# A change to a kernel

A Trainium2 kernel in Tile for eight cores. Each change is traced through the code before it is run; then its result is given, and at the end why.

## The inputs

From the reference program:

~~~python
kernel_name = 'mk_xattn_ffn_d1_seqx_r2_c2380f'
_drawn_inputs = setup_float32
def setup_float32(seed: int=0):
    np.random.seed(seed)
    _w = jnp.asarray
    def _rec_inputs():
        import jax
        import jax.numpy as jnp
        _rk = jax.random.key(0)
        x = -0.0003929 + 0.9999 * jax.random.normal(jax.random.fold_in(_rk, 1), (8, 512, 2048), jnp.float32)
        _lenS = 512 - jax.random.randint(jax.random.fold_in(_rk, 7), (8,), 0, max(1, 512 // 4) + 1, jnp.int32)
        _lenS2 = 512 - jax.random.randint(jax.random.fold_in(_rk, 8), (8,), 0, max(1, 512 // 4) + 1, jnp.int32)
        _ctx_4096P = jax.random.normal(jax.random.fold_in(_rk, 11), (8, 16, 2048), jnp.float32)
        _ctx_4096c = jax.random.dirichlet(jax.random.fold_in(_rk, 511), 0.3 * jnp.ones((16,), jnp.float32), (8, 512))
        _ctx_4096t = jnp.einsum('bsk,bkd->bsd', _ctx_4096c, _ctx_4096P)
        _ctx_4096t = _ctx_4096t * jax.lax.rsqrt(jnp.mean(jnp.square(_ctx_4096t)) + 1e-12) * 0.953939
        ctx_4096 = 2.81802e-05 + 1.00001 * (_ctx_4096t + 0.3 * jax.random.normal(jax.random.fold_in(_rk, 611), (8, 512, 2048), jnp.float32))
        return (x, ctx_4096)
    x, ctx_4096 = _rec_inputs()
    def _L0_xattn_setup():
        import jax, jax.numpy as jnp
        import numpy as np
        EMB_DIM = 256
        HEADS = 8
        key = jax.random.key(0)
        kq, kk, kv = jax.random.split(key, 3)
        B, C, N = (8, EMB_DIM, 2048)
        q = jax.random.normal(kq, (B, C, N), dtype=jnp.float32)
        k = jax.random.normal(kk, (B, C, N), dtype=jnp.float32)
        v = jax.random.normal(kv, (B, C, N), dtype=jnp.float32)
        return {'q': q, 'k': k, 'v': v}
    _L0_xattn_all = _L0_xattn_setup()
    _L0_xattn_in = {k: v for k, v in _L0_xattn_all.items() if k in ()}
    del _L0_xattn_all
    def _L0_ffn_setup():
        import jax, jax.numpy as jnp
        import numpy as np
        LORA_SCALE = 16.0 / jnp.sqrt(16.0)
        TOP_K = 2
        key = jax.random.key(0)
        k1, k2, k3, k4 = jax.random.split(key, 4)
        B_, S, D, O, E, R = (4, 1024, 2048, 2048, 4, 16)
        x = jax.random.normal(k1, (B_, S, D), dtype=jnp.float32)
        router_w = jax.random.normal(k2, (E, D), dtype=jnp.float32) * 0.02
        A = jax.random.normal(k3, (E, R, D), dtype=jnp.float32) * 0.02
        B = jax.random.normal(k4, (O,), dtype=jnp.float32)
        B = jax.random.normal(k4, (E, O, R), dtype=jnp.float32) * 0.02
        return {'x': x, 'router_w': router_w, 'A': A, 'B': B}
    _L0_ffn_all = _L0_ffn_setup()
    _L0_ffn_in = {k: v for k, v in _L0_ffn_all.items() if k in ('router_w', 'A', 'B')}
    del _L0_ffn_all
    return {'x': x, 'ctx_4096': ctx_4096, 'L0_ffn_router_w': _L0_ffn_in['router_w'], 'L0_ffn_A': _L0_ffn_in['A'], 'L0_ffn_B': _L0_ffn_in['B']}
def setup_float32(seed=0):
    import zlib
    import numpy as np
    out = dict(_drawn_inputs(seed))
    spreads = {}
    factors = {}
    for name, (base, spread) in spreads.items():
        noise = np.random.default_rng([zlib.crc32(name.encode()), seed]).standard_normal(out[name].shape)
        drawn = base * np.exp(spread * noise) if base else spread * noise
        out[name] = jnp.asarray(drawn.astype(out[name].dtype))
    for name, factor in factors.items():
        out[name] = (out[name] * factor).astype(out[name].dtype)
    return out
def setup_inputs():
    return {k: jnp.asarray(v).astype(jnp.bfloat16) for k, v in setup_float32(0).items()}
~~~

## The kernel

This version passes the check below.

~~~python
from concourse import mybir, bass
from concourse.libnrt import PhysicalAddress, get_dma_mask_from_physical, logical_to_physical_core_id
from concourse.masks import make_identity
BF = mybir.dt.bfloat16
F32 = mybir.dt.float32
OP = mybir.AluOpType
ACT = mybir.ActivationFunctionType
AX = mybir.AxisListType
P = 128
N = 2048
NB = 16
T = 4
E, R = 4, 16
ER = E * R
KW = E + ER
EPS = 1e-5
NSEM = 3
NWARM = 40
KPE = (0,)
def input_shard_spec():
    b = ("core_a", "core_b", "hbm")
    return {"x": (b, None, None), "ctx_4096": (b, None, None)}
def kernel(tc, ins, outs):
    nc = tc.nc
    xf = ins["x"].rearrange("a (t p) n -> (a t) p n", p=P)
    cf = ins["ctx_4096"].rearrange("a (t p) n -> (a t) p n", p=P)
    of = outs[0].rearrange("b (t p) n -> (b t) p n", p=P)
    V, S, G, PE = nc.vector, nc.scalar, nc.gpsimd, nc.tensor
    with (
        tc.sbuf_pool(name="const", bufs=1) as const,
        tc.sbuf_pool(name="io", bufs=1) as io,
        tc.sbuf_pool(name="work", bufs=2) as work,
        tc.sbuf_pool(name="small", bufs=3) as small,
        tc.psum_pool(name="ps_tp", bufs=2) as ps_tp,
        tc.psum_pool(name="ps_mm", bufs=3) as ps_mm,
        tc.psum_pool(name="ps_kv", bufs=1) as ps_kv,
        tc.psum_pool(name="ps_ga", bufs=1) as ps_ga,
        tc.psum_pool(name="ps_pj", bufs=1) as ps_pj,
    ):
        I32 = mybir.dt.int32
        xt = [io.tile([P, N], BF, name=f"x{t}") for t in range(T)]
        xT = [io.tile([P, NB, P], BF, name=f"xT{t}") for t in range(T)]
        cT = [io.tile([P, NB, P], BF, name=f"cT{t}") for t in range(T)]
        ct = [None] * T
        ot = xt
        recv = [[io.tile([P, N], BF, name=f"recv{r}_{t}") if r else None for t in range(T)] for r in range(8)]
        def load_x(t):
            nc.sync.dma_start(out=xt[t][:], in_=xf[t])
        def load_c(t):
            ct[t] = work.tile([P, N], BF, name="c")
            nc.sync.dma_start(out=ct[t][:], in_=cf[t])
        def load_xT(t):
            nc.sync.dma_start_transpose(out=xT[t][:], in_=xf[t])
        def load_cT(t):
            nc.sync.dma_start_transpose(out=cT[t][:], in_=cf[t])
        nc.sync.dma_start(out=xt[0][:, 0:1024], in_=xf[0][:, 0:1024])
        nc.sync.dma_start(out=xt[0][:, 1024:2048], in_=xf[0][:, 1024:2048])
        load_c(0)
        wrow = work.tile([P, N], BF, name="ekT")
        nc.sync.dma_start(out=wrow[0:E, :], in_=ins["L0_ffn_router_w"][:, :])
        nc.sync.dma_start(out=wrow[E:KW, :], in_=ins["L0_ffn_A"].rearrange("e r n -> (e r) n"))
        load_cT(0)
        load_xT(0)
        bnat = work.tile([P, E, N // P, R], BF, name="aT4", bufs=1)
        nc.sync.dma_start(out=bnat[:], in_=ins["L0_ffn_B"].rearrange("e (p j) r -> p e j r", p=P))
        load_xT(1)
        load_x(1)
        load_c(1)
        load_cT(1)
        for t in (2, 3):
            load_xT(t)
            load_cT(t)
        for t in (2, 3):
            load_x(t)
            load_c(t)
        ident = const.tile([P, P], BF, name="ident")
        make_identity(nc, ident[:])
        mhalf = const.tile([P, 1], F32, name="mhalf")
        G.memset(mhalf[:], -0.5)
        ones = const.tile([P, P], BF, name="ones")
        G.memset(ones[:], 1.0)
        mxn = [const.tile([P, P], BF, name=f"mxn{i}") for i in range(4)]
        gmp = [const.tile([P, P], BF, name=f"gm{i}") for i in range(2)]
        for m in mxn + gmp:
            G.memset(m[:], 0.0)
        sel = const.tile([P, 8, 2, 64], BF, name="sel")
        G.tensor_copy(
            out=sel[:],
            in_=ident[:, 0:16].rearrange("p (j g) -> p j g", g=2).unsqueeze(3).to_broadcast([P, 8, 2, 64]),
        )
        ones_bd = const.tile([P, P], BF, name="ones_bd")
        G.memset(ones_bd[:], 0.0)
        G.memset(ones_bd[0:64, 0:64], 1.0)
        G.memset(ones_bd[64:128, 64:128], 1.0)
        ones2 = const.tile([P, 2], BF, name="ones2")
        G.memset(ones2[:], 0.0)
        G.memset(ones2[0:64, 0:1], 1.0)
        G.memset(ones2[64:128, 1:2], 1.0)
        invn = const.tile([P, 1], BF, name="invn")
        G.memset(invn[:], 1.0 / N)
        GW = KW + 1
        wc = const.tile([P, NB, GW], BF, name="wc")
        G.memset(wc[:, :, KW:GW], 1.0 / N)
        l8 = [const.tile([P, 8], F32, name=f"l8_{i}") for i in range(2)]
        for i in range(2):
            G.memset(l8[i][:], -3.0e38)
        bT = const.tile([P, N], BF, name="bT")
        G.memset(bT[ER:P, :], 0.0)
        sumw = const.tile([P, KW], F32, name="sumw")
        bjer = const.tile([P, NB, E, R], BF, name="bjer")
        G.tensor_copy(out=bjer[:], in_=bnat[:].rearrange("p e j r -> p j e r"))
        def warmup(n):
            wu = ps_mm.tile([P, 512], F32, name="mm")
            for i in range(n):
                PE.matmul(wu[:, 0:P], lhsT=ident[:], rhs=ident[:], start=True, stop=True)
        def weights_w():
            for h in range(2):
                wp = ps_mm.tile([P, 8, P], BF, name="mm")
                for j in range(8):
                    PE.transpose(wp[:, j, 0:KW], wrow[0:KW, (h * 8 + j) * P : (h * 8 + j + 1) * P], ident[0:KW, 0:KW])
                S.copy(wc[:, h * 8 : h * 8 + 8, 0:KW], wp[:, :, 0:KW])
        def weights_b():
            sp = ps_pj.tile([P, 512], F32, name="pj")
            for j in range(NB):
                PE.matmul(sp[:, 0:KW], lhsT=ones[:], rhs=wc[:, j, 0:KW], start=(j == 0), stop=(j == NB - 1))
            S.copy(sumw[:], sp[:, 0:KW])
            bTv = bT[:].rearrange("k (p j) -> k j p", j=NB)
            for h in range(2):
                bp = ps_mm.tile([P, 8, P], BF, name="mm")
                for j in range(8):
                    PE.transpose(bp[0:ER, j, :], bjer[:, h * 8 + j].rearrange("p e r -> p (e r)"), ident[:])
                S.copy(bTv[0:ER, h * 8 : h * 8 + 8, :], bp[0:ER])
        class St:
            pass
        def moments(ga, sx, w):
            dg = small.tile([P, P], F32, name="dg", bufs=2)
            ss = small.tile([P, 1], F32, name="ss")
            V.scalar_tensor_tensor(out=dg[:], in0=ga, scalar=1.0 / N, in1=ident[:], op0=OP.mult, op1=OP.mult, accum_out=ss[:])
            nmean = small.tile([P, 1], F32, name="nmean", bufs=5)
            V.tensor_scalar(out=nmean[:], in0=sx, scalar1=-1.0, scalar2=None, op0=OP.mult)
            V.scalar_tensor_tensor(out=w, in0=sx, scalar=nmean[:], in1=ss[:], op0=OP.mult, op1=OP.add)
            V.tensor_scalar(out=w, in0=w, scalar1=0.0, scalar2=EPS, op0=OP.max, op1=OP.add)
            return nmean
        def rsqrt(w):
            y = small.tile([P, 1], F32, name="y")
            u = small.tile([P, 1], F32, name="u")
            hw = small.tile([P, 1], F32, name="hw")
            yi = y[:].bitcast(I32)
            V.tensor_scalar(out=yi, in0=w[:].bitcast(I32), scalar1=1, scalar2=None, op0=OP.logical_shift_right)
            V.tensor_scalar(out=hw[:], in0=w[:], scalar1=-0.5, scalar2=None, op0=OP.mult)
            V.tensor_scalar(out=yi, in0=yi, scalar1=-1, scalar2=0x5F3759DF, op0=OP.mult, op1=OP.add)
            for i in range(2):
                V.scalar_tensor_tensor(out=u[:], in0=y[:], scalar=y[:], in1=hw[:], op0=OP.mult, op1=OP.mult)
                V.scalar_tensor_tensor(out=y[:], in0=u[:], scalar=1.5, in1=y[:], op0=OP.add, op1=OP.mult)
            return y
        wln = const.tile([P, T], F32, name="wln")
        rln = const.tile([P, T], F32, name="rln")
        def st_bn(d):
            x = xt[d.t]
            st = small.tile([P, 4, V.BN_STATS_DIM], F32, name="st", bufs=1)
            for k in range(4):
                V.bn_stats(out=st[:, k, :], in_=x[:, k * 512 : (k + 1) * 512])
            d.mv = small.tile([P, V.BN_AGGR_DIM], F32, name="mv")
            V.bn_aggr(out=d.mv[:], in_=st[:])
            V.tensor_scalar(out=wln[:, d.t : d.t + 1], in0=d.mv[:, 1:2], scalar1=EPS, scalar2=None, op0=OP.add)
        def st_stats(d):
            t = d.t
            ga = ps_ga.tile([P, 512], F32, name="ga")
            pj = ps_pj.tile([P, 512], F32, name="pj")
            for b in range(NB):
                PE.matmul(ga[:, 0:P], lhsT=xT[t][:, b], rhs=xT[t][:, b], start=(b == 0), stop=(b == NB - 1))
                PE.matmul(pj[:, 0:1], lhsT=xT[t][:, b], rhs=invn[:], start=(b == 0), stop=(b == NB - 1))
            d.nmean = moments(ga[:, 0:P], pj[:, 0:1], wln[:, t : t + 1])
        def st_pow(lo, hi):
            G.tensor_tensor(out=rln[:, lo:hi], in0=wln[:, lo:hi], in1=mhalf[:].to_broadcast([P, hi - lo]), op=OP.pow)
        def st_q0(d):
            x = xt[d.t]
            V.tensor_scalar(out=x[:], in0=x[:], scalar1=d.mv[:, 0:1], scalar2=rln[:, d.t : d.t + 1], op0=OP.subtract, op1=OP.mult)
        def st_q(d):
            x, rstd = xt[d.t], rln[:, d.t : d.t + 1]
            nb = small.tile([P, 1], F32, name="nb")
            V.tensor_tensor(out=nb[:], in0=d.nmean[:], in1=rstd, op=OP.mult)
            for h in range(4):
                hs = slice(h * 512, (h + 1) * 512)
                S.activation(x[:, hs], x[:, hs], ACT.Identity, bias=nb[:], scale=rstd)
        def st_km1(d):
            c = ct[d.t]
            d.m1 = work.tile([P, 1024], BF, name="m1", bufs=1)
            V.tensor_tensor(out=d.m1[:, 0:1024], in0=c[:, 0:1024], in1=c[:, 1024:2048], op=OP.max)
        def st_km2(d):
            m1 = d.m1
            V.tensor_tensor(out=m1[:, 0:512], in0=m1[:, 0:512], in1=m1[:, 512:1024], op=OP.max)
            V.tensor_tensor(out=m1[:, 0:256], in0=m1[:, 0:256], in1=m1[:, 256:512], op=OP.max)
            km = small.tile([P, 1], F32, name="km")
            V.tensor_reduce(out=km[:], in_=m1[:, 0:256], axis=AX.X, op=OP.max, negate=True)
            d.dk = small.tile([P, P], BF, name="dk")
            V.tensor_scalar(out=d.dk[:], in0=ident[:], scalar1=km[:], scalar2=None, op0=OP.mult)
        def st_qmax(d, h):
            if h == 0:
                d.mT = [None, None]
            d.mT[h] = small.tile([P, P], BF, name=f"mT{h}")
            mx = mxn[(d.t % 2) * 2 + h]
            tp = ps_tp.tile([P, 8, P], BF, name="tp")
            for j in range(8):
                b = h * 8 + j
                PE.transpose(tp[:, j, :], xt[d.t][:, b * P : (b + 1) * P], ident[:])
            V.tensor_reduce(
                out=mx[:, 0:16].rearrange("p (j g) -> p j g", g=2),
                in_=tp[:].rearrange("p j (g c) -> p j g c", g=2),
                axis=AX.X, op=OP.max, negate=True,
            )
            PE.transpose(tp[:, 0, :], mx[:], ident[:])
            S.copy(d.mT[h][:], tp[:, 0, :])
        def st_ek(d):
            t = d.t
            d.kvp = kv = ps_kv.tile([P, 512], F32, name="kv")
            d.ekT = ekT = work.tile([P, NB, P], BF, name="ekT")
            if t in KPE:
                for k in range(4):
                    bs = slice(k * 4, (k + 1) * 4)
                    kp = ps_mm.tile([P, 512], F32, name="mm")
                    PE.matmul(kp[:], lhsT=ident[:], rhs=cT[t][:, bs, :], start=True, stop=False)
                    PE.matmul(kp[:], lhsT=ones[:], rhs=d.dk[:].unsqueeze(1).to_broadcast([P, 4, P]), start=False, stop=True)
                    S.activation(ekT[:, bs, :], kp[:].rearrange("p (j c) -> p j c", c=P), ACT.Exp)
            else:
                PE.matmul(kv[:, 384:512], lhsT=ones[:], rhs=d.dk[:], start=True, stop=True)
                mB = small.tile([P, P], BF, name="mB", bufs=2)
                S.copy(mB[:], kv[:, 384:512])
                for h in range(2):
                    bs = slice(h * 8, (h + 1) * 8)
                    V.tensor_tensor(
                        out=ekT[:, bs, :], in0=cT[t][:, bs, :], in1=mB[:].unsqueeze(1).to_broadcast([P, 8, P]), op=OP.add
                    )
                    S.activation(ekT[:, bs, :], ekT[:, bs, :], ACT.Exp)
        def st_kv(d):
            t, kv, ekT = d.t, d.kvp, d.ekT
            for b in range(NB):
                PE.matmul(kv[:, 0:P], lhsT=ekT[:, b, :], rhs=cT[t][:, b, :], start=(b == 0), stop=(b == NB - 1))
            for b in range(NB):
                PE.matmul(kv[:, P : P + 1], lhsT=ekT[:, b, :], rhs=ones[:, 0:1], start=(b == 0), stop=(b == NB - 1))
            kr = small.tile([P, 1], F32, name="kr")
            V.reciprocal(kr[:], kv[:, P : P + 1])
            d.kvs = small.tile([P, P], BF, name="kvs")
            V.scalar_tensor_tensor(out=d.kvs[:], in0=kv[:, 0:P], scalar=kr[:], in1=ones_bd[:], op0=OP.mult, op1=OP.mult)
        def st_sub(d):
            q = xt[d.t]
            for k in range(4):
                cs = slice(k * 512, (k + 1) * 512)
                sp = ps_mm.tile([P, 512], F32, name="mm")
                PE.matmul(sp[:], lhsT=ident[:], rhs=q[:, cs], start=True, stop=False)
                for j in range(4):
                    b = k * 4 + j
                    PE.matmul(
                        sp[:, j * P : (j + 1) * P],
                        lhsT=sel[:, b % 8].rearrange("p g c -> p (g c)"),
                        rhs=d.mT[b // 8][:], start=False, stop=(j == 3),
                    )
                S.activation(q[:, cs], sp[:], ACT.Exp)
        def st_attn(d):
            t, e = d.t, xt[d.t]
            rx = [None, None]
            aT = [None] * 4
            def sums(h):
                sc_ps = d.kvp[:, 256 + h * 16 : 272 + h * 16]
                for j in range(8):
                    b = h * 8 + j
                    PE.matmul(sc_ps[:, j * 2 : j * 2 + 2], lhsT=e[:, b * P : (b + 1) * P], rhs=ones2[:], start=True, stop=True)
                rx[h] = small.tile([P, 16], F32, name="rx")
                V.reciprocal(rx[h][:], sc_ps)
            def attn(k):
                ap = ps_mm.tile([P, 512], F32, name="mm")
                for j in range(4):
                    b = k * 4 + j
                    PE.matmul(ap[:, j * P : (j + 1) * P], lhsT=e[:, b * P : (b + 1) * P], rhs=d.kvs[:], start=True, stop=True)
                r0 = (k % 2) * 8
                aT[k] = work.tile([P, 4, P], BF, name="aT", bufs=4)
                V.tensor_tensor(
                    out=aT[k][:].rearrange("p b (g c) -> p (b g) c", g=2),
                    in0=ap[:].rearrange("p (b c) -> p b c", c=64),
                    in1=rx[k // 2][:, r0 : r0 + 8].unsqueeze(2).to_broadcast([P, 8, 64]), op=OP.mult,
                )
            def resid(k):
                bs = slice(k * 4, (k + 1) * 4)
                xp = ps_mm.tile([P, 512], F32, name="mm")
                PE.matmul(xp[:], lhsT=ident[:], rhs=aT[k][:], start=True, stop=False)
                PE.matmul(xp[:], lhsT=ident[:], rhs=xT[t][:, bs, :], start=False, stop=True)
                S.copy(xT[t][:, bs, :], xp[:].rearrange("p (j c) -> p j c", c=P))
            sums(0)
            attn(0)
            attn(1)
            sums(1)
            resid(0)
            attn(2)
            resid(1)
            attn(3)
            resid(2)
            resid(3)
        def st_gram(d):
            t = d.t
            d.ga = ps_ga.tile([P, 512], F32, name="ga")
            d.pj = ps_pj.tile([P, 512], F32, name="pj")
            for b in range(NB):
                PE.matmul(d.ga[:, 0:P], lhsT=xT[t][:, b], rhs=xT[t][:, b], start=(b == 0), stop=(b == NB - 1))
                PE.matmul(d.pj[:, 0:GW], lhsT=xT[t][:, b], rhs=wc[:, b, :], start=(b == 0), stop=(b == NB - 1))
        def st_gates1(d):
            pj = d.pj
            w = small.tile([P, 1], F32, name="w")
            nmean = moments(d.ga[:, 0:P], pj[:, KW:GW], w[:])
            l = l8[d.t % 2]
            V.scalar_tensor_tensor(out=l[:, 0:E], in0=sumw[:, 0:E], scalar=nmean[:], in1=pj[:, 0:E], op0=OP.mult, op1=OP.add)
            d.r2 = r2 = rsqrt(w)
            d.top = top = small.tile([P, 8], F32, name="top")
            V.max(out=top[:], in_=l[:])
            ntop = small.tile([P, 1], F32, name="ntop")
            V.scalar_tensor_tensor(out=ntop[:], in0=top[:, 0:1], scalar=-1.0, in1=r2[:], op0=OP.mult, op1=OP.mult)
            d.eg = small.tile([P, E], F32, name="eg")
            S.activation(d.eg[:], l[:, 0:E], ACT.Exp, bias=ntop[:], scale=r2[:])
            d.hm = small.tile([P, ER], F32, name="hm", bufs=2)
            V.scalar_tensor_tensor(out=d.hm[:], in0=sumw[:, E:KW], scalar=nmean[:], in1=pj[:, E:KW], op0=OP.mult, op1=OP.add)
        def st_gates2(d):
            l = l8[d.t % 2]
            g = small.tile([P, E], F32, name="g")
            gs = small.tile([P, 1], F32, name="gs")
            V.scalar_tensor_tensor(
                out=g[:], in0=l[:, 0:E], scalar=d.top[:, 1:2], in1=d.eg[:], op0=OP.is_ge, op1=OP.mult, accum_out=gs[:]
            )
            sc = small.tile([P, 1], F32, name="sc")
            V.reciprocal(sc[:], gs[:])
            V.scalar_tensor_tensor(out=sc[:], in0=d.r2[:], scalar=4.0, in1=sc[:], op0=OP.mult, op1=OP.mult)
            gm = gmp[d.t % 2]
            V.scalar_tensor_tensor(
                out=gm[:, 0:ER].rearrange("p (e r) -> p e r", e=E),
                in0=d.hm[:].rearrange("p (e r) -> p e r", e=E), scalar=sc[:],
                in1=g[:].unsqueeze(2).to_broadcast([P, E, R]), op0=OP.mult, op1=OP.mult,
            )
            gp = d.pj[:, 256:320].bitcast(BF)
            PE.transpose(gp, gm[:], ident[:])
            d.gT = small.tile([P, P], BF, name="gT")
            S.copy(d.gT[:], gp)
        def st_out(d):
            t = d.t
            for k in range(4):
                cs = slice(k * 512, (k + 1) * 512)
                fp = ps_tp.tile([P, 512], F32, name="tp")
                PE.matmul(fp[:], lhsT=d.gT[:], rhs=bT[:, cs], start=True, stop=False)
                for j in range(4):
                    PE.matmul(fp[:, j * P : (j + 1) * P], lhsT=xT[t][:, k * 4 + j], rhs=ident[:], start=False, stop=(j == 3))
                S.copy(ot[t][:, cs], fp[:])
        ds = []
        for t in range(T):
            d = St()
            d.t = t
            ds.append(d)
        with tc.manual_schedule(engines={mybir.EngineType.DVE}):
            warmup(NWARM)
            weights_w()
            st_bn(ds[0])
            st_pow(0, 1)
            st_km1(ds[0])
            st_q0(ds[0])
            st_km2(ds[0])
            st_qmax(ds[0], 0)
            st_qmax(ds[0], 1)
            st_ek(ds[0])
            st_sub(ds[0])
            st_km1(ds[1])
            st_km2(ds[1])
            st_kv(ds[0])
            st_stats(ds[1])
            st_pow(1, 2)
            st_attn(ds[0])
            weights_b()
            st_gram(ds[0])
            st_q(ds[1])
            for t in range(T):
                nx = ds[t + 1] if t + 1 < T else None
                if nx:
                    st_ek(nx)
                st_gates1(ds[t])
                if nx:
                    st_qmax(nx, 0)
                st_gates2(ds[t])
                if nx:
                    st_qmax(nx, 1)
                    if t + 2 < T:
                        st_km1(ds[t + 2])
                        st_km2(ds[t + 2])
                    st_kv(nx)
                    st_sub(nx)
                    if t == 0:
                        st_stats(ds[2])
                        st_stats(ds[3])
                        st_pow(2, 4)
                    if t + 2 < T:
                        st_q(ds[t + 2])
                    st_out(ds[t])
                    st_attn(nx)
                    st_gram(nx)
                else:
                    st_out(ds[t])
        shared = [recv[r][t][:] for r in range(1, 8) for t in range(T)]
        groups = [[1], [2, 3], [4, 5, 6, 7]]
        with tc.collective(replica_groups=[list(range(8))], shared_outs=shared, sems=NSEM * T) as cc:
            for arm in tc.SwitchCoreId([mybir.EngineType.Pool, mybir.EngineType.SP], n=512):
                rank = arm.logical % 8
                if rank == 0:
                    cc.wait_entry_barrier(synchronizes=shared)
                    for t in range(T):
                        nc.sync.dma_start(out=of[t], in_=ot[t][:])
                        for gi, grp in enumerate(groups):
                            n = 0
                            for r in grp:
                                src = logical_to_physical_core_id(arm.logical + r, arm.node_id_4, trn_type="TRN2")
                                n += get_dma_mask_from_physical(src, arm.pa.phys).bit_count()
                            cc.wait_inc(cc.sems[t * NSEM + gi], n, acquire=[recv[r][t][:] for r in grp])
                            for r in grp:
                                nc.sync.dma_start(out=of[r * T + t], in_=recv[r][t][:])
                else:
                    dphys = logical_to_physical_core_id(arm.logical - rank, arm.node_id_4, trn_type="TRN2")
                    dst = PhysicalAddress.from_phys(dphys)
                    mask = get_dma_mask_from_physical(arm.pa.phys, dphys)
                    gi = next(i for i, grp in enumerate(groups) if rank in grp)
                    for t in range(T):
                        cc.remote_dma(
                            recv[rank][t][:], ot[t][:], remote_sem=cc.sems[t * NSEM + gi],
                            pid=dst.pnc, routing_id=dst.rid, dma_engine_mask=mask,
                        )
~~~

## The check

Each version is built for the chip and then run in the instruction-level simulator with its race detector on. The run must end, and the outputs must be finite and agree with the reference within bounds. A version can fail by a data race, a semaphore race, a deadlock, NaN or inf, wrong values, a read of memory that it has not written, or a refusal by the build. The simulator fills memory that was never written with NaN and refuses most reads of bytes that still belong to an earlier tile. Tile gives a tile its slot at its first write; tiles of one tag take their slots in the order in which the code first writes them, while other ready work may be reordered; a deadlock over slots is found when the kernel is built.

## Change 1, to the kernel above

~~~diff
--- before.py
+++ after.py
@@ -1,4 +1,4 @@
-from concourse import mybir, bass
+from concourse import mybir
 from concourse.libnrt import PhysicalAddress, get_dma_mask_from_physical, logical_to_physical_core_id
 from concourse.masks import make_identity
 BF = mybir.dt.bfloat16
@@ -16,7 +16,6 @@
 EPS = 1e-5
 NSEM = 3
 NWARM = 40
-KPE = (0,)
 def input_shard_spec():
     b = ("core_a", "core_b", "hbm")
     return {"x": (b, None, None), "ctx_4096": (b, None, None)}
@@ -46,33 +45,27 @@
         recv = [[io.tile([P, N], BF, name=f"recv{r}_{t}") if r else None for t in range(T)] for r in range(8)]
         def load_x(t):
             nc.sync.dma_start(out=xt[t][:], in_=xf[t])
-        def load_c(t):
-            ct[t] = work.tile([P, N], BF, name="c")
-            nc.sync.dma_start(out=ct[t][:], in_=cf[t])
         def load_xT(t):
             nc.sync.dma_start_transpose(out=xT[t][:], in_=xf[t])
         def load_cT(t):
             nc.sync.dma_start_transpose(out=cT[t][:], in_=cf[t])
         nc.sync.dma_start(out=xt[0][:, 0:1024], in_=xf[0][:, 0:1024])
         nc.sync.dma_start(out=xt[0][:, 1024:2048], in_=xf[0][:, 1024:2048])
-        load_c(0)
+        load_cT(0)
         wrow = work.tile([P, N], BF, name="ekT")
         nc.sync.dma_start(out=wrow[0:E, :], in_=ins["L0_ffn_router_w"][:, :])
         nc.sync.dma_start(out=wrow[E:KW, :], in_=ins["L0_ffn_A"].rearrange("e r n -> (e r) n"))
-        load_cT(0)
+        load_xT(1)
         load_xT(0)
-        bnat = work.tile([P, E, N // P, R], BF, name="aT4", bufs=1)
+        load_x(1)
+        load_cT(1)
+        bnat = work.tile([P, E, N // P, R], BF, name="bnat", bufs=1)
         nc.sync.dma_start(out=bnat[:], in_=ins["L0_ffn_B"].rearrange("e (p j) r -> p e j r", p=P))
-        load_xT(1)
-        load_x(1)
-        load_c(1)
-        load_cT(1)
-        for t in (2, 3):
-            load_xT(t)
-            load_cT(t)
-        for t in (2, 3):
-            load_x(t)
-            load_c(t)
+        load_xT(2)
+        load_cT(2)
+        load_x(2)
+        load_xT(3)
+        load_cT(3)
         ident = const.tile([P, P], BF, name="ident")
         make_identity(nc, ident[:])
         mhalf = const.tile([P, 1], F32, name="mhalf")
@@ -119,11 +112,11 @@
                 for j in range(8):
                     PE.transpose(wp[:, j, 0:KW], wrow[0:KW, (h * 8 + j) * P : (h * 8 + j + 1) * P], ident[0:KW, 0:KW])
                 S.copy(wc[:, h * 8 : h * 8 + 8, 0:KW], wp[:, :, 0:KW])
-        def weights_b():
             sp = ps_pj.tile([P, 512], F32, name="pj")
             for j in range(NB):
                 PE.matmul(sp[:, 0:KW], lhsT=ones[:], rhs=wc[:, j, 0:KW], start=(j == 0), stop=(j == NB - 1))
             S.copy(sumw[:], sp[:, 0:KW])
+        def weights_b():
             bTv = bT[:].rearrange("k (p j) -> k j p", j=NB)
             for h in range(2):
                 bp = ps_mm.tile([P, 8, P], BF, name="mm")
@@ -141,18 +134,16 @@
             V.scalar_tensor_tensor(out=w, in0=sx, scalar=nmean[:], in1=ss[:], op0=OP.mult, op1=OP.add)
             V.tensor_scalar(out=w, in0=w, scalar1=0.0, scalar2=EPS, op0=OP.max, op1=OP.add)
             return nmean
-        def rsqrt(w):
-            y = small.tile([P, 1], F32, name="y")
+        def rsqrt(w, y):
             u = small.tile([P, 1], F32, name="u")
             hw = small.tile([P, 1], F32, name="hw")
-            yi = y[:].bitcast(I32)
-            V.tensor_scalar(out=yi, in0=w[:].bitcast(I32), scalar1=1, scalar2=None, op0=OP.logical_shift_right)
-            V.tensor_scalar(out=hw[:], in0=w[:], scalar1=-0.5, scalar2=None, op0=OP.mult)
+            yi = y.bitcast(I32)
+            V.tensor_scalar(out=yi, in0=w.bitcast(I32), scalar1=1, scalar2=None, op0=OP.logical_shift_right)
+            V.tensor_scalar(out=hw[:], in0=w, scalar1=-0.5, scalar2=None, op0=OP.mult)
             V.tensor_scalar(out=yi, in0=yi, scalar1=-1, scalar2=0x5F3759DF, op0=OP.mult, op1=OP.add)
             for i in range(2):
-                V.scalar_tensor_tensor(out=u[:], in0=y[:], scalar=y[:], in1=hw[:], op0=OP.mult, op1=OP.mult)
-                V.scalar_tensor_tensor(out=y[:], in0=u[:], scalar=1.5, in1=y[:], op0=OP.add, op1=OP.mult)
-            return y
+                V.scalar_tensor_tensor(out=u[:], in0=y, scalar=y, in1=hw[:], op0=OP.mult, op1=OP.mult)
+                V.scalar_tensor_tensor(out=y, in0=u[:], scalar=1.5, in1=y, op0=OP.add, op1=OP.mult)
         wln = const.tile([P, T], F32, name="wln")
         rln = const.tile([P, T], F32, name="rln")
         def st_bn(d):
@@ -166,11 +157,11 @@
         def st_stats(d):
             t = d.t
             ga = ps_ga.tile([P, 512], F32, name="ga")
-            pj = ps_pj.tile([P, 512], F32, name="pj")
             for b in range(NB):
                 PE.matmul(ga[:, 0:P], lhsT=xT[t][:, b], rhs=xT[t][:, b], start=(b == 0), stop=(b == NB - 1))
-                PE.matmul(pj[:, 0:1], lhsT=xT[t][:, b], rhs=invn[:], start=(b == 0), stop=(b == NB - 1))
-            d.nmean = moments(ga[:, 0:P], pj[:, 0:1], wln[:, t : t + 1])
+            for b in range(NB):
+                PE.matmul(ga[:, P : P + 1], lhsT=xT[t][:, b], rhs=invn[:], start=(b == 0), stop=(b == NB - 1))
+            d.nmean = moments(ga[:, 0:P], ga[:, P : P + 1], wln[:, t : t + 1])
         def st_pow(lo, hi):
             G.tensor_tensor(out=rln[:, lo:hi], in0=wln[:, lo:hi], in1=mhalf[:].to_broadcast([P, hi - lo]), op=OP.pow)
         def st_q0(d):
@@ -180,126 +171,124 @@
             x, rstd = xt[d.t], rln[:, d.t : d.t + 1]
             nb = small.tile([P, 1], F32, name="nb")
             V.tensor_tensor(out=nb[:], in0=d.nmean[:], in1=rstd, op=OP.mult)
-            for h in range(4):
-                hs = slice(h * 512, (h + 1) * 512)
-                S.activation(x[:, hs], x[:, hs], ACT.Identity, bias=nb[:], scale=rstd)
+            V.tensor_scalar(out=x[:, 0:1024], in0=x[:, 0:1024], scalar1=rstd, scalar2=nb[:], op0=OP.mult, op1=OP.add)
+            S.activation(x[:, 1024:2048], x[:, 1024:2048], ACT.Identity, bias=nb[:], scale=rstd)
         def st_km1(d):
-            c = ct[d.t]
-            d.m1 = work.tile([P, 1024], BF, name="m1", bufs=1)
-            V.tensor_tensor(out=d.m1[:, 0:1024], in0=c[:, 0:1024], in1=c[:, 1024:2048], op=OP.max)
+            c = cT[d.t]
+            d.m1 = work.tile([P, 8, P], BF, name="m1", bufs=1)
+            V.tensor_tensor(out=d.m1[:], in0=c[:, 0:8], in1=c[:, 8:16], op=OP.max)
         def st_km2(d):
             m1 = d.m1
-            V.tensor_tensor(out=m1[:, 0:512], in0=m1[:, 0:512], in1=m1[:, 512:1024], op=OP.max)
-            V.tensor_tensor(out=m1[:, 0:256], in0=m1[:, 0:256], in1=m1[:, 256:512], op=OP.max)
+            V.tensor_tensor(out=m1[:, 0:4], in0=m1[:, 0:4], in1=m1[:, 4:8], op=OP.max)
+            V.tensor_tensor(out=m1[:, 0:2], in0=m1[:, 0:2], in1=m1[:, 2:4], op=OP.max)
+            V.tensor_tensor(out=m1[:, 0:1], in0=m1[:, 0:1], in1=m1[:, 1:2], op=OP.max)
+        def st_km3(d, host):
+            kp = host.kvp[:, 320:384].bitcast(BF)
+            PE.transpose(kp, d.m1[:, 0], ident[:])
             km = small.tile([P, 1], F32, name="km")
-            V.tensor_reduce(out=km[:], in_=m1[:, 0:256], axis=AX.X, op=OP.max, negate=True)
+            V.tensor_reduce(out=km[:], in_=kp, axis=AX.X, op=OP.max, negate=True)
             d.dk = small.tile([P, P], BF, name="dk")
             V.tensor_scalar(out=d.dk[:], in0=ident[:], scalar1=km[:], scalar2=None, op0=OP.mult)
-        def st_qmax(d, h):
+        def st_mB(d, host):
+            PE.matmul(host.kvp[:, 384:512], lhsT=ones[:], rhs=d.dk[:], start=True, stop=True)
+            d.mB = small.tile([P, P], BF, name="mB", bufs=2)
+            S.copy(d.mB[:], host.kvp[:, 384:512])
+        def st_qT(d, h):
             if h == 0:
-                d.mT = [None, None]
+                d.mT, d.tp = [None, None], [None, None]
             d.mT[h] = small.tile([P, P], BF, name=f"mT{h}")
-            mx = mxn[(d.t % 2) * 2 + h]
-            tp = ps_tp.tile([P, 8, P], BF, name="tp")
+            d.tp[h] = ps_tp.tile([P, 8, P], BF, name="tp")
             for j in range(8):
                 b = h * 8 + j
-                PE.transpose(tp[:, j, :], xt[d.t][:, b * P : (b + 1) * P], ident[:])
+                PE.transpose(d.tp[h][:, j, :], xt[d.t][:, b * P : (b + 1) * P], ident[:])
+        def st_mx(d, h):
+            mx = mxn[(d.t % 2) * 2 + h]
             V.tensor_reduce(
                 out=mx[:, 0:16].rearrange("p (j g) -> p j g", g=2),
-                in_=tp[:].rearrange("p j (g c) -> p j g c", g=2),
+                in_=d.tp[h][:].rearrange("p j (g c) -> p j g c", g=2),
                 axis=AX.X, op=OP.max, negate=True,
             )
-            PE.transpose(tp[:, 0, :], mx[:], ident[:])
-            S.copy(d.mT[h][:], tp[:, 0, :])
+        def st_mT(d, h):
+            mx = mxn[(d.t % 2) * 2 + h]
+            PE.transpose(d.tp[h][:, 0, :], mx[:], ident[:])
+            S.copy(d.mT[h][:], d.tp[h][:, 0, :])
+        def st_kvp(d):
+            d.kvp = ps_kv.tile([P, 512], F32, name="kv")
+            d.ekT = work.tile([P, NB, P], BF, name="ekT")
+        def st_ek_pe(d, k):
+            bs = slice(k * 4, (k + 1) * 4)
+            kp = ps_mm.tile([P, 512], F32, name="mm")
+            PE.matmul(kp[:], lhsT=ident[:], rhs=cT[d.t][:, bs, :], start=True, stop=False)
+            PE.matmul(kp[:], lhsT=ones[:], rhs=d.dk[:].unsqueeze(1).to_broadcast([P, 4, P]), start=False, stop=True)
+            S.activation(d.ekT[:, bs, :], kp[:].rearrange("p (j c) -> p j c", c=P), ACT.Exp)
         def st_ek(d):
-            t = d.t
-            d.kvp = kv = ps_kv.tile([P, 512], F32, name="kv")
-            d.ekT = ekT = work.tile([P, NB, P], BF, name="ekT")
-            if t in KPE:
-                for k in range(4):
-                    bs = slice(k * 4, (k + 1) * 4)
-                    kp = ps_mm.tile([P, 512], F32, name="mm")
-                    PE.matmul(kp[:], lhsT=ident[:], rhs=cT[t][:, bs, :], start=True, stop=False)
-                    PE.matmul(kp[:], lhsT=ones[:], rhs=d.dk[:].unsqueeze(1).to_broadcast([P, 4, P]), start=False, stop=True)
-                    S.activation(ekT[:, bs, :], kp[:].rearrange("p (j c) -> p j c", c=P), ACT.Exp)
-            else:
-                PE.matmul(kv[:, 384:512], lhsT=ones[:], rhs=d.dk[:], start=True, stop=True)
-                mB = small.tile([P, P], BF, name="mB", bufs=2)
-                S.copy(mB[:], kv[:, 384:512])
-                for h in range(2):
-                    bs = slice(h * 8, (h + 1) * 8)
-                    V.tensor_tensor(
-                        out=ekT[:, bs, :], in0=cT[t][:, bs, :], in1=mB[:].unsqueeze(1).to_broadcast([P, 8, P]), op=OP.add
-                    )
-                    S.activation(ekT[:, bs, :], ekT[:, bs, :], ACT.Exp)
+            for h in range(2):
+                bs = slice(h * 8, (h + 1) * 8)
+                V.tensor_tensor(
+                    out=d.ekT[:, bs, :], in0=cT[d.t][:, bs, :], in1=d.mB[:].unsqueeze(1).to_broadcast([P, 8, P]), op=OP.add
+                )
+                S.activation(d.ekT[:, bs, :], d.ekT[:, bs, :], ACT.Exp)
         def st_kv(d):
             t, kv, ekT = d.t, d.kvp, d.ekT
             for b in range(NB):
                 PE.matmul(kv[:, 0:P], lhsT=ekT[:, b, :], rhs=cT[t][:, b, :], start=(b == 0), stop=(b == NB - 1))
             for b in range(NB):
                 PE.matmul(kv[:, P : P + 1], lhsT=ekT[:, b, :], rhs=ones[:, 0:1], start=(b == 0), stop=(b == NB - 1))
+        def st_kvs(d):
             kr = small.tile([P, 1], F32, name="kr")
-            V.reciprocal(kr[:], kv[:, P : P + 1])
+            V.reciprocal(kr[:], d.kvp[:, P : P + 1])
             d.kvs = small.tile([P, P], BF, name="kvs")
-            V.scalar_tensor_tensor(out=d.kvs[:], in0=kv[:, 0:P], scalar=kr[:], in1=ones_bd[:], op0=OP.mult, op1=OP.mult)
-        def st_sub(d):
+            V.scalar_tensor_tensor(out=d.kvs[:], in0=d.kvp[:, 0:P], scalar=kr[:], in1=ones_bd[:], op0=OP.mult, op1=OP.mult)
+        def st_sub(d, k):
             q = xt[d.t]
-            for k in range(4):
-                cs = slice(k * 512, (k + 1) * 512)
-                sp = ps_mm.tile([P, 512], F32, name="mm")
-                PE.matmul(sp[:], lhsT=ident[:], rhs=q[:, cs], start=True, stop=False)
-                for j in range(4):
-                    b = k * 4 + j
-                    PE.matmul(
-                        sp[:, j * P : (j + 1) * P],
-                        lhsT=sel[:, b % 8].rearrange("p g c -> p (g c)"),
-                        rhs=d.mT[b // 8][:], start=False, stop=(j == 3),
-                    )
-                S.activation(q[:, cs], sp[:], ACT.Exp)
-        def st_attn(d):
-            t, e = d.t, xt[d.t]
-            rx = [None, None]
-            aT = [None] * 4
-            def sums(h):
-                sc_ps = d.kvp[:, 256 + h * 16 : 272 + h * 16]
-                for j in range(8):
-                    b = h * 8 + j
-                    PE.matmul(sc_ps[:, j * 2 : j * 2 + 2], lhsT=e[:, b * P : (b + 1) * P], rhs=ones2[:], start=True, stop=True)
-                rx[h] = small.tile([P, 16], F32, name="rx")
-                V.reciprocal(rx[h][:], sc_ps)
-            def attn(k):
-                ap = ps_mm.tile([P, 512], F32, name="mm")
-                for j in range(4):
-                    b = k * 4 + j
-                    PE.matmul(ap[:, j * P : (j + 1) * P], lhsT=e[:, b * P : (b + 1) * P], rhs=d.kvs[:], start=True, stop=True)
-                r0 = (k % 2) * 8
-                aT[k] = work.tile([P, 4, P], BF, name="aT", bufs=4)
-                V.tensor_tensor(
-                    out=aT[k][:].rearrange("p b (g c) -> p (b g) c", g=2),
-                    in0=ap[:].rearrange("p (b c) -> p b c", c=64),
-                    in1=rx[k // 2][:, r0 : r0 + 8].unsqueeze(2).to_broadcast([P, 8, 64]), op=OP.mult,
+            cs = slice(k * 512, (k + 1) * 512)
+            sp = ps_mm.tile([P, 512], F32, name="mm")
+            PE.matmul(sp[:], lhsT=ident[:], rhs=q[:, cs], start=True, stop=False)
+            for j in range(4):
+                b = k * 4 + j
+                PE.matmul(
+                    sp[:, j * P : (j + 1) * P],
+                    lhsT=sel[:, b % 8].rearrange("p g c -> p (g c)"),
+                    rhs=d.mT[b // 8][:], start=False, stop=(j == 3),
                 )
-            def resid(k):
-                bs = slice(k * 4, (k + 1) * 4)
-                xp = ps_mm.tile([P, 512], F32, name="mm")
-                PE.matmul(xp[:], lhsT=ident[:], rhs=aT[k][:], start=True, stop=False)
-                PE.matmul(xp[:], lhsT=ident[:], rhs=xT[t][:, bs, :], start=False, stop=True)
-                S.copy(xT[t][:, bs, :], xp[:].rearrange("p (j c) -> p j c", c=P))
-            sums(0)
-            attn(0)
-            attn(1)
-            sums(1)
-            resid(0)
-            attn(2)
-            resid(1)
-            attn(3)
-            resid(2)
-            resid(3)
-        def st_gram(d):
+            S.activation(q[:, cs], sp[:], ACT.Exp)
+        def st_sums(d, h):
+            if h == 0:
+                d.rx, d.aT = [None, None], [None] * 4
+            sc_ps = d.kvp[:, 256 + h * 16 : 272 + h * 16]
+            e = xt[d.t]
+            for j in range(8):
+                b = h * 8 + j
+                PE.matmul(sc_ps[:, j * 2 : j * 2 + 2], lhsT=e[:, b * P : (b + 1) * P], rhs=ones2[:], start=True, stop=True)
+            d.rx[h] = small.tile([P, 16], F32, name="rx")
+        def st_rx(d, h):
+            V.reciprocal(d.rx[h][:], d.kvp[:, 256 + h * 16 : 272 + h * 16])
+        def st_attn(d, k):
+            e = xt[d.t]
+            ap = ps_mm.tile([P, 512], F32, name="mm")
+            for j in range(4):
+                b = k * 4 + j
+                PE.matmul(ap[:, j * P : (j + 1) * P], lhsT=e[:, b * P : (b + 1) * P], rhs=d.kvs[:], start=True, stop=True)
+            r0 = (k % 2) * 8
+            d.aT[k] = work.tile([P, 4, P], BF, name="aT", bufs=4)
+            V.tensor_tensor(
+                out=d.aT[k][:].rearrange("p b (g c) -> p (b g) c", g=2),
+                in0=ap[:].rearrange("p (b c) -> p b c", c=64),
+                in1=d.rx[k // 2][:, r0 : r0 + 8].unsqueeze(2).to_broadcast([P, 8, 64]), op=OP.mult,
+            )
+        def st_resid(d, k):
             t = d.t
-            d.ga = ps_ga.tile([P, 512], F32, name="ga")
-            d.pj = ps_pj.tile([P, 512], F32, name="pj")
-            for b in range(NB):
+            bs = slice(k * 4, (k + 1) * 4)
+            xp = ps_mm.tile([P, 512], F32, name="mm")
+            PE.matmul(xp[:], lhsT=ident[:], rhs=xT[t][:, bs, :], start=True, stop=False)
+            PE.matmul(xp[:], lhsT=ident[:], rhs=d.aT[k][:], start=False, stop=True)
+            S.copy(xT[t][:, bs, :], xp[:].rearrange("p (j c) -> p j c", c=P))
+        def st_gram(d, k):
+            t = d.t
+            if k == 0:
+                d.ga = ps_ga.tile([P, 512], F32, name="ga")
+                d.pj = ps_pj.tile([P, 512], F32, name="pj")
+            for b in range(k * 4, k * 4 + 4):
                 PE.matmul(d.ga[:, 0:P], lhsT=xT[t][:, b], rhs=xT[t][:, b], start=(b == 0), stop=(b == NB - 1))
                 PE.matmul(d.pj[:, 0:GW], lhsT=xT[t][:, b], rhs=wc[:, b, :], start=(b == 0), stop=(b == NB - 1))
         def st_gates1(d):
@@ -308,7 +297,8 @@
             nmean = moments(d.ga[:, 0:P], pj[:, KW:GW], w[:])
             l = l8[d.t % 2]
             V.scalar_tensor_tensor(out=l[:, 0:E], in0=sumw[:, 0:E], scalar=nmean[:], in1=pj[:, 0:E], op0=OP.mult, op1=OP.add)
-            d.r2 = r2 = rsqrt(w)
+            d.r2 = r2 = small.tile([P, 1], F32, name="r2")
+            rsqrt(w[:], r2[:])
             d.top = top = small.tile([P, 8], F32, name="top")
             V.max(out=top[:], in_=l[:])
             ntop = small.tile([P, 1], F32, name="ntop")
@@ -333,71 +323,133 @@
                 in0=d.hm[:].rearrange("p (e r) -> p e r", e=E), scalar=sc[:],
                 in1=g[:].unsqueeze(2).to_broadcast([P, E, R]), op0=OP.mult, op1=OP.mult,
             )
+        def st_gT(d):
             gp = d.pj[:, 256:320].bitcast(BF)
-            PE.transpose(gp, gm[:], ident[:])
+            PE.transpose(gp, gmp[d.t % 2][:], ident[:])
             d.gT = small.tile([P, P], BF, name="gT")
             S.copy(d.gT[:], gp)
-        def st_out(d):
+        def st_out(d, k):
             t = d.t
-            for k in range(4):
-                cs = slice(k * 512, (k + 1) * 512)
-                fp = ps_tp.tile([P, 512], F32, name="tp")
-                PE.matmul(fp[:], lhsT=d.gT[:], rhs=bT[:, cs], start=True, stop=False)
-                for j in range(4):
-                    PE.matmul(fp[:, j * P : (j + 1) * P], lhsT=xT[t][:, k * 4 + j], rhs=ident[:], start=False, stop=(j == 3))
-                S.copy(ot[t][:, cs], fp[:])
+            cs = slice(k * 512, (k + 1) * 512)
+            fp = ps_tp.tile([P, 512], F32, name="tp")
+            PE.matmul(fp[:], lhsT=d.gT[:], rhs=bT[:, cs], start=True, stop=False)
+            for j in range(4):
+                PE.matmul(fp[:, j * P : (j + 1) * P], lhsT=xT[t][:, k * 4 + j], rhs=ident[:], start=False, stop=(j == 3))
+            S.copy(ot[t][:, cs], fp[:])
         ds = []
         for t in range(T):
             d = St()
             d.t = t
             ds.append(d)
-        with tc.manual_schedule(engines={mybir.EngineType.DVE}):
+        def attention(d, mid):
+            st_kvs(d)
+            st_rx(d, 0)
+            st_attn(d, 0)
+            st_attn(d, 1)
+            mid()
+            st_resid(d, 0)
+            st_rx(d, 1)
+            st_attn(d, 2)
+            st_resid(d, 1)
+            st_attn(d, 3)
+            st_gram(d, 0)
+            st_resid(d, 2)
+            st_gram(d, 1)
+            st_resid(d, 3)
+        ENG = mybir.EngineType
+        with tc.manual_schedule(engines={ENG.DVE, ENG.PE, ENG.Activation}):
+            d0, d1, d2, d3 = ds
             warmup(NWARM)
+            st_bn(d0)
+            st_pow(0, 1)
+            st_kvp(d0)
             weights_w()
-            st_bn(ds[0])
-            st_pow(0, 1)
-            st_km1(ds[0])
-            st_q0(ds[0])
-            st_km2(ds[0])
-            st_qmax(ds[0], 0)
-            st_qmax(ds[0], 1)
-            st_ek(ds[0])
-            st_sub(ds[0])
-            st_km1(ds[1])
-            st_km2(ds[1])
-            st_kv(ds[0])
-            st_stats(ds[1])
+            st_km1(d0)
+            st_q0(d0)
+            st_km2(d0)
+            st_qT(d0, 0)
+            st_qT(d0, 1)
+            st_km3(d0, d0)
+            st_mx(d0, 0)
+            st_ek_pe(d0, 0)
+            st_ek_pe(d0, 1)
+            st_mT(d0, 0)
+            st_ek_pe(d0, 2)
+            st_mx(d0, 1)
+            st_ek_pe(d0, 3)
+            st_sub(d0, 0)
+            st_sub(d0, 1)
+            st_mT(d0, 1)
+            st_kv(d0)
+            st_sub(d0, 2)
+            st_stats(d1)
             st_pow(1, 2)
-            st_attn(ds[0])
+            st_sums(d0, 0)
+            st_sub(d0, 3)
+            st_sums(d0, 1)
+            def mid0():
+                st_q(d1)
+            attention(d0, mid0)
+            st_km1(d1)
+            st_km2(d1)
+            st_km3(d1, d0)
+            st_mB(d1, d0)
             weights_b()
-            st_gram(ds[0])
-            st_q(ds[1])
+            st_gram(d0, 2)
+            st_gram(d0, 3)
             for t in range(T):
-                nx = ds[t + 1] if t + 1 < T else None
-                if nx:
-                    st_ek(nx)
-                st_gates1(ds[t])
-                if nx:
-                    st_qmax(nx, 0)
-                st_gates2(ds[t])
-                if nx:
-                    st_qmax(nx, 1)
-                    if t + 2 < T:
-                        st_km1(ds[t + 2])
-                        st_km2(ds[t + 2])
-                    st_kv(nx)
-                    st_sub(nx)
+                d = ds[t]
+                n = ds[t + 1] if t + 1 < T else None
+                m = ds[t + 2] if t + 2 < T else None
+                if n:
+                    st_kvp(n)
+                    st_ek(n)
+                    st_qT(n, 0)
+                    st_qT(n, 1)
+                st_gates1(d)
+                if n:
+                    st_mx(n, 0)
+                    st_mT(n, 0)
+                    st_kv(n)
+                st_gates2(d)
+                if n:
+                    st_sub(n, 0)
+                    st_sub(n, 1)
+                st_gT(d)
+                if n:
+                    st_mx(n, 1)
+                    st_mT(n, 1)
+                    if m:
+                        st_km1(m)
+                    st_sums(n, 0)
+                st_out(d, 0)
+                st_out(d, 1)
+                if n:
+                    st_sub(n, 2)
+                    st_sub(n, 3)
+                st_out(d, 2)
+                st_out(d, 3)
+                if n:
+                    st_sums(n, 1)
                     if t == 0:
-                        st_stats(ds[2])
-                        st_stats(ds[3])
-                        st_pow(2, 4)
-                    if t + 2 < T:
-                        st_q(ds[t + 2])
-                    st_out(ds[t])
-                    st_attn(nx)
-                    st_gram(nx)
-                else:
-                    st_out(ds[t])
+                        st_stats(d2)
+                        st_pow(2, 3)
+                        load_x(3)
+                    def mid():
+                        if m:
+                            st_km2(m)
+                            st_km3(m, n)
+                            st_mB(m, n)
+                    attention(n, mid)
+                    if t == 0:
+                        st_q(d2)
+                    if t == 1:
+                        st_q(d3)
+                    st_gram(n, 2)
+                    st_gram(n, 3)
+                    if t == 0:
+                        st_stats(d3)
+                        rsqrt(wln[:, 3:4], rln[:, 3:4])
         shared = [recv[r][t][:] for r in range(1, 8) for t in range(T)]
         groups = [[1], [2, 3], [4, 5, 6, 7]]
         with tc.collective(replica_groups=[list(range(8))], shared_outs=shared, sems=NSEM * T) as cc:
~~~

### Trace

1. Diff, hunk by hunk.
 - The `bass` import, `KPE` and `load_c` go; DMA loads are reordered; `bnat` gets its own name, still `bufs=1`.
 - `load_x(3)` moves into the schedule.
 - The `sumw` matmuls (tag "pj") move from `weights_b` into `weights_w`.
 - `rsqrt` takes APs and writes its result in place.
 - `st_stats` puts the mean sum in column P of the "ga" bank and drops its "pj" tile.
 - `st_q` is split between VectorE and ScalarE.
 - `st_km1`/`st_km2` work on `cT`; `st_km3` transposes into columns 320:384 of a host's "kv" bank; `st_mB` uses 384:512.
 - `st_qmax` splits into `st_qT`, `st_mx`, `st_mT`. `st_ek`, `st_kv`, `st_sub`, attention, gram, gates and out split into smaller pieces.
 - `manual_schedule` now covers DVE, PE and Activation, with a new call order.
 - Pool sizes are unchanged: tp 2, mm 3, kv 1, ga 1, pj 1, eight banks in all.

2. Removed names. `bass` has no remaining use. `ct` is still created but no longer read: `st_km1` uses `c = cT[d.t]`, written by `load_cT(t)` for t = 0..3. `load_x(0)` is the two half DMAs, `load_x(1)` and `load_x(2)` are at the top, and `load_x(3)` is traced at t = 0 before `st_q(d3)` at t = 1. All four x tiles have a writer before their first read.

3. Is the new key maximum the same quantity? `cT[p, b, token]` is reduced over b by 8, 4, 2, 1, leaving `m1[:, 0]` as [channel, token]. `PE.transpose(kp, d.m1[:, 0], ident[:])` gives [token, channel], and the reduce over X covers the remaining 128. That is the maximum over 2048 per token. The output is 64 fp32 columns bitcast to 128 bf16, unit step and even length. VectorE may read bf16 from PSUM. The values agree.

4. The "kv" bank shares several groups. The Trainium skill's PSUM page says `first_mm` clears bits of the whole bank × quadrants, not data, so only an open group is at risk. `st_kv` runs 16 matmuls into 0:128, then 16 into column 128, contiguous on PE in manual order. For d0 the transpose from `st_km3(d0, d0)` comes before `st_kv(d0)`. `st_sums(d0, 0)` comes after it. No group is open when another start is issued.

5. "kv" slot turnover, `bufs=1`. d0's last uses are `st_km3(d1, d0)` and `st_mB(d1, d0)`, both before the loop. At t = 0, `st_kvp(d1)` only calls `tile()`; d1's first write is `st_kv(d1)`. d1's last use is in `mid`, `st_mB(d2, d1)`, before t = 1 writes d2's. This turnover has no cycle.

6. "tp" slots, 2. `st_qT(n, 0)` and `st_qT(n, 1)` fill both. `st_mT(n, 0)` frees the first and `st_mT(n, 1)` the second; `st_out(d, 0)` and `st_out(d, 1)` come after both. `st_gates1(d)` between them uses no tp tile. In order.

7. "mm" slots, 3. In `attention`, attn(0) and attn(1) take two, each freed by its VectorE multiply; `rx[0]` and `kvs` are issued first on DVE. resid(0) is drained by ScalarE. In `mid0`, `st_q(d1)` waits on `rln` from `st_pow(1, 2)`, whose `wln` comes from `st_stats(d1)`, already earlier on DVE. Nothing waits on later work here.

8. "pj", 1 slot. `sp` in `weights_w` is read by `S.copy(sumw[:], sp[:, 0:KW])`. d0's pj starts in `st_gram(d0, 0)` and ends with `S.copy(d.gT[:], gp)` in `st_gT(d0)` at t = 0. d1's pj starts in `attention(d1, mid)`, later on every engine.

9. "ga", 1 slot, walked in first-write order.
 - `st_stats(d1)`: written, then read by its `moments` on DVE at once. Freed.
 - `st_gram(d0, 0)` in `attention(d0, mid0)`: held through `st_gram(d0, 3)`, read by `st_gates1(d0)` at t = 0. Freed.
 - t = 0, `st_stats(d2)`: written and read by its `moments`. Freed.
 - t = 0, `attention(d1, mid)`: `st_gram(d1, 0)` takes the slot; `st_gram(n, 2)` and `st_gram(n, 3)` finish it. Its reader is `moments(d.ga[:, 0:P], ...)` in `st_gates1(d1)`, traced at t = 1.
 - t = 0, immediately after `st_gram(n, 3)`: `if t == 0: st_stats(d3)`. This calls `ga = ps_ga.tile([P, 512], F32, name="ga")` and writes it with PE matmuls.

10. Question: can d3's tile obtain the slot? d1's tile is released only after its last reader, the DVE instructions in `st_gates1(d1)`. d3's matmuls therefore wait for those. On DVE, which `manual_schedule(engines={ENG.DVE, ENG.PE, ENG.Activation})` keeps in written order, the `moments` of `st_stats(d3)` and the `rsqrt(wln[:, 3:4], rln[:, 3:4])` precede `st_gates1(d1)`. Those moments read what d3's matmuls write. The chain is: d3 matmuls → slot release → `st_gates1(d1)` on DVE → d3 moments on DVE → d3 matmuls. It closes.

11. Could another slot break it? `ps_ga` has `bufs=1`, and both call sites give the name "ga". Could DVE put `st_gates1(d1)` first? DVE is in the manual set, so no. PE, also manual, has `st_stats(d3)` ahead of t = 1's PE work as well. The earlier code differs: it called `st_stats(ds[2])` and `st_stats(ds[3])` together after `st_gates1(ds[0])` and before `st_gram(nx)`, when no gram tile was held.

12. Remaining places. `st_q` on VectorE takes two fp32 [P, 1] scalars, the same dtype. `rsqrt` on a `wln` column bitcasts a 4-byte slice at byte 12 to int32, aligned. In `moments` each VectorE instruction has one PSUM tensor input: ga with ident, then the column P sum with `nmean` and `ss` as [P, 1] SBUF operands. "m1", 1 slot: `st_km1(m)` follows `st_km3` of the previous tile. The shift to 24 bytes of extra small tiles is negligible.

13. Weighing. Values, operands and the other tags close. The "ga" slot at the end of t = 0 forms a cycle on every schedule the manual order permits, and slots are resolved during the build, before any simulated instruction. The forecast is a deadlock over the single "ga" buffer, between `st_stats(d3)` and `st_gates1(d1)`.

Verdict before the run: it deadlocks (chance of passing: 3 in 100).

### Result

The version deadlocked.

~~~text
concourse.bass_interp.DeadlockException: Deadlock detected!
Tile ga_927 (needed by I-928, InstMatmult from kernel.py::161) is waiting for a slot of tag 'ga' (without tag= or offset=, a tile's tag is its name) of pool 'ps_ga' (bufs=1); all of that tag's slots are held by ga_881.
If the tiles on a line above must be live at the same time, raise bufs= for their tag or give some of them another tag.
Core 0, ins I-929, InstMatmult from kernel.py::161 deadlocked waiting for instruction I-928, InstMatmult from kernel.py::161 to start in instruction I-929
Core 0, ins I-930, InstMatmult from kernel.py::161 deadlocked waiting for instruction I-929, InstMatmult from kernel.py::161 to start in instruction I-930
Core 0, ins I-938, InstMatmult from kernel.py::161 deadlocked waiting for instruction I-937, InstMatmult from kernels/tile_own_5
~~~

## Trying a fix

Steps 9 and 10 found this. Line 161 is the first matmul of `st_stats`; ga_927, needed by I-928, is d3's tile, and ga_881 is likely d1's gram tile. `st_stats(d3)` must be traced while no gram tile is held: beside `st_stats(d2)`, before `attention(n, mid)`.

~~~diff
--- before.py
+++ after.py
@@ -436,4 +436,6 @@
                         st_pow(2, 3)
                         load_x(3)
+                        st_stats(d3)
+                        rsqrt(wln[:, 3:4], rln[:, 3:4])
                     def mid():
                         if m:
@@ -448,7 +450,4 @@
                     st_gram(n, 2)
                     st_gram(n, 3)
-                    if t == 0:
-                        st_stats(d3)
-                        rsqrt(wln[:, 3:4], rln[:, 3:4])
         shared = [recv[r][t][:] for r in range(1, 8) for t in range(T)]
         groups = [[1], [2, 3], [4, 5, 6, 7]]
~~~

The "ga" turns become d2's statistics, d3's statistics, then d1's gram, each read before the next first write; the gram's next claimant comes after `st_gates1(d1)`. The "nmean" tag has five slots, enough while d2's and d3's values wait for `st_q`. The kv, tp, pj and mm tags also turn over in written order, and no tile is added. What remains is a numerical or simulator fault that the deadlock hid, a small risk. Chance of passing: 88 in 100.

The patched version passed the check.

The holder ga_881 is d1's gram tile: it is the "ga" tile first written just before d3's, and its readers in `st_gates1(d1)` are still to come. The pass confirms the cycle over the "ga" slot and bears out the values and the other tags; the patched version was not run on a chip. The patch cures the fault for the check. It gives up only the late place of d3's statistics, behind d1's gram. The place that the try names, beside `st_stats(d2)`, is not the only one without a held gram tile: trip t = 1, after `st_gates1(d1)` and before `st_gram(d2, 0)`, serves too.

## Why change 1 failed

A tile's slot in a `bufs=1` tag is released only after its last access, here a read. So neither that read nor anything it waits for may need the next tile, and on an in-order engine this includes all the work written ahead of it. The rule rests on Tile's handling of tags and on the written order under `manual_schedule`. Before the change, `st_stats(ds[3])` stood before `st_gram(nx)`, after `st_gates1(ds[0])` had read the previous gram.

On a chip. The build stops while the instructions are being ordered, so no program exists and nothing reaches a chip.

The trace in hindsight. The forecast was right; steps 9 and 10 decided it, and the message confirms them. Step 12 is false in "shift to 24 bytes of extra small tiles is negligible": the one-column tile "y" merely becomes "r2" in the same pool, so that rename adds 0 bytes, and no printed line gives 24. Step 5 is false in "d1's last use is in `mid`": `st_rx(d, 1)` in `attention` reads `d.kvp` after `mid()`; it is still written before `st_kv(d2)` of trip t = 1, so the step's conclusion stands. Step 12 should also say at most one PSUM input, since the last instruction of `moments` reads only `w`, which is in SBUF.

To carry over. When a stage that allocates from a `bufs=1` tag is moved in a manually ordered schedule, list that tag's tiles in first-write order. Check for each that neither its last access nor anything that access waits for depends on the next tile, counting the work written earlier on each in-order engine as something waited for.
